# A change to a kernel

A Trainium2 kernel in raw Bass. Each change is traced through the code before it is run; then its result is given, and at the end why.

## The inputs

From the reference program:

~~~python
kernel_name = 'mk_gnn_resnorm_d2_gnn_r16_fe69d6'
_drawn_inputs = setup_inputs
def setup_inputs(seed: int=0):
    np.random.seed(seed)
    _w = jnp.asarray
    def _rec_inputs():
        import jax
        import jax.numpy as jnp
        _gk = jax.random.key(seed)
        x = -0.0004402 + 1 * jax.random.normal(jax.random.fold_in(_gk, 1), (6250, 16), jnp.float32)
        src = jax.random.randint(jax.random.fold_in(_gk, 2), (200000,), 0, 6250, jnp.int32)
        dst = jax.random.randint(jax.random.fold_in(_gk, 3), (200000,), 0, 6250, jnp.int32)
        _o = jnp.argsort(dst, stable=True)
        src = src[_o]
        dst = dst[_o]
        edge_attr_16 = -3.57403e-05 + 0.999761 * jax.random.normal(jax.random.fold_in(_gk, 12), (200000, 16), jnp.float32)
        return (x, src, dst, edge_attr_16)
    x, src, dst, edge_attr_16 = _rec_inputs()
    def _L0_gnn_setup():
        import jax, jax.numpy as jnp
        import numpy as np
        N_NODES = 1875
        N_EDGES = 18750
        IN_FEATS = 16
        OUT_FEATS = 16
        EDGE_DIM = 16
        key = jax.random.key(seed)
        ks = jax.random.split(key, 8)
        feat = jax.random.normal(ks[0], (N_NODES, IN_FEATS), dtype=jnp.float32)
        efeat = jax.random.normal(ks[1], (N_EDGES, EDGE_DIM), dtype=jnp.float32)
        W_msg = jax.random.normal(ks[2], (EDGE_DIM, IN_FEATS * OUT_FEATS), dtype=jnp.float32) * 0.1
        b_msg = jnp.zeros((IN_FEATS * OUT_FEATS,), dtype=jnp.float32)
        W_attn = jax.random.normal(ks[3], (EDGE_DIM, IN_FEATS * OUT_FEATS), dtype=jnp.float32) * 0.1
        b_attn = jnp.zeros((IN_FEATS * OUT_FEATS,), dtype=jnp.float32)
        src = jax.random.randint(ks[4], (N_EDGES,), 0, N_NODES, dtype=jnp.int32)
        dst = jax.random.randint(ks[5], (N_EDGES,), 0, N_NODES, dtype=jnp.int32)
        return {'feat': feat, 'efeat': efeat, 'W_msg': W_msg, 'b_msg': b_msg, 'W_attn': W_attn, 'b_attn': b_attn, 'src': src, 'dst': dst}
    _L0_gnn_all = _L0_gnn_setup()
    _L0_gnn_in = {k: v for k, v in _L0_gnn_all.items() if k in ('W_msg', 'b_msg', 'W_attn', 'b_attn')}
    del _L0_gnn_all
    def _L1_gnn_setup():
        import jax, jax.numpy as jnp
        import numpy as np
        N_NODES = 6250
        N_EDGES = 200000
        D_FEAT = 16
        key = jax.random.key(seed)
        k1, k2, k3 = jax.random.split(key, 3)
        x = jax.random.normal(k1, (N_NODES, D_FEAT), dtype=jnp.float32)
        edge_index = jax.random.randint(k2, (2, N_EDGES), 0, N_NODES, dtype=jnp.int64)
        edge_attr = jax.random.normal(k3, (N_EDGES, D_FEAT), dtype=jnp.float32)
        return {'x': x, 'edge_index': edge_index, 'edge_attr': edge_attr}
    _L1_gnn_all = _L1_gnn_setup()
    _L1_gnn_in = {k: v for k, v in _L1_gnn_all.items() if k in ()}
    del _L1_gnn_all
    return {'x': x, 'src': src, 'dst': dst, 'edge_attr_16': edge_attr_16, 'L0_gnn_W_msg': _L0_gnn_in['W_msg'], 'L0_gnn_b_msg': _L0_gnn_in['b_msg'], 'L0_gnn_W_attn': _L0_gnn_in['W_attn'], 'L0_gnn_b_attn': _L0_gnn_in['b_attn']}
def setup_inputs(seed=0):
    import zlib
    import numpy as np
    out = dict(_drawn_inputs(seed))
    spreads = {'L0_gnn_b_msg': (0.0, 0.1), 'L0_gnn_b_attn': (0.0, 0.1)}
    factors = {}
    for name, (base, spread) in spreads.items():
        noise = np.random.default_rng([zlib.crc32(name.encode()), seed]).standard_normal(out[name].shape)
        drawn = base * np.exp(spread * noise) if base else spread * noise
        out[name] = jnp.asarray(drawn.astype(out[name].dtype))
    for name, factor in factors.items():
        out[name] = (out[name] * factor).astype(out[name].dtype)
    return out
~~~

## The kernel

This version passes the check below. Parts that the changes do not touch are left out, as marked.

~~~python
import concourse.bass as bass
from concourse import mybir
from contextlib import ExitStack
import math
N = 6250
E = 200000
L = 8
NC = 49
NP = 128 * NC
EB = 512
NB = 391
EC = 1563
EP = 128 * EC
CH = 32
# ... lines 15 to 21 stand in the diff
DW = 640
MW = 640
ZROW = NR + RC
K = 100
# ... lines 26 to 30 left out
NQE = 4
def plan(upto):
    done, t = [-5, -1], 0
    while len(done) < NQ:
        if upto(t + 1) >= min(CH * (len(done) + 1), EC):
            done.append(t)
        else:
            t += 1
# ... lines 39 to 48 stand in the diff
BATCH = [(0, REST - 4), (REST - 4, REST - 2), (REST - 2, REST)]
DEG = [c + c % 2 for c in CAPS]
BINS = 64
LOB, HB = 21, 26
NBT = NB + 5
# ... lines 54 to 60 stand in the diff
    return min((s for s in ([8] * e + [6] * f for e in range(9) for f in range(4)) if sum(s) == d), key=len)
GRP, FIRST, LAST = [], [], []
for k in range(NC):
    FIRST.append(len(GRP))
    for a, n in enumerate(sizes(DEG[k])):
        GRP.append((k, sum(sizes(DEG[k])[:a]), n, a))
    LAST.append(len(GRP) - 1)
NGR = len(GRP)
# ... lines 69 to 74 left out
AT, OLD, at, held = [], [], 0, []
for g in range(NGR):
    n = GRP[g][2]
    if at + n > RING:
        at = 0
# ... lines 80 to 85 left out
while c < NGR:
    i = len(STEPS)
    cons = c if MADE.get(LAST[GRP[c][0]], i) < i else None
    spare = cons is not None and p < NGR and i % 12 == 6 and c + 1 < NGR and p > LAST[GRP[c + 1][0]]
    prod = p if not spare and p < NGR and (OLD[p] is None or USED.get(OLD[p], i) <= i - 2) else None
    STEPS.append((prod, cons))
    if prod is not None:
        MADE[p] = i
        p += 1
    if cons is not None:
# ... lines 96 to 102 stand in the diff
    k, n = GRP[g][0], GRP[g][2]
    if at + n > FR:
        at = 0
    over = [h for h, lo, m in held if lo < at + n and at < lo + m] + [LAST[k - 4]] * (k >= 4)
    held = [(h, lo, m) for h, lo, m in held if h not in over] + [(g, at, n)]
    FAT.append(at)
    FOLD.append(max(over) if over else None)
    at += n
SEGS = [[g] for g in range(LAST[0] + 1)]
# ... lines 112 to 123 left out
def gnn_kernel(nc, xt, dst, src, ea, eat, es, wc, cst, cst2, out):
    f32, bf16, i32 = mybir.dt.float32, mybir.dt.bfloat16, mybir.dt.int32
    ALU, ACT, AX = mybir.AluOpType, mybir.ActivationFunctionType, mybir.AxisListType
# ... lines 127 to 137 left out
    with ctx:
        def sb(name, shape, dt=f32):
            return ctx.enter_context(nc.sbuf_tensor(name, shape, dt))
        def sem(name):
            return ctx.enter_context(nc.semaphore(name))
        AR = sb("AR", [128, ARENA])
        def arena(lowest=0):
            used = [lowest]
            def take(shape, dt=f32):
                size = math.prod(shape[1:])
                words = size // 2 if dt == bf16 else size
                lo = used[0]
                used[0] += words + words % 2
                assert used[0] <= ARENA, used[0]
                x = AR[0:shape[0], lo:lo + words]
                x = x if dt == f32 else x.bitcast(dt)
                dims = "abcd"[:len(shape) - 1]
                if len(shape) > 2:
                    x = x.rearrange(f"p ({' '.join(dims)}) -> p {' '.join(dims)}", **dict(zip(dims, shape[1:])))
# ... lines 157 to 171 stand in the diff
        WD = prep([17, 512])
# ... lines 173 to 181 stand in the diff
        NB05, SCL, OFS, KKC = (CS2[:, 50 * x:50 * x + 50] for x in range(4))
        WWC, PADM, RPOS = CS2[:, 200:250], CS2[:, 250:299], CS2[:, 300:300 + NC]
# ... lines 184 to 204 stand in the diff
        QI = sb("QI", [128, 50], i32)
        EM = gen([128, 3, L * 512])
        BF = RH.rearrange("p c v k -> p (c v k)")[:, 0:4096].rearrange("p (b e) -> p b e", b=8)
        CB = sb("CB", [128, 50])
        SS = sb("SS", [128, 50])
        DG = sb("DG", [128, NC])
        T1 = gen([128, NC])
        TI = gen([128, NC], i32)
        TJ = gen([128, NC], i32)
# ... lines 214 to 278 left out
        SCR = [EMF[:, 4096 + QW * i:4096 + QW * i + QW] for i in range(16)]
# ... lines 280 to 285 left out
        XN = gen([128, NC, 16])
        Y = gen([128, NC, 16])
        Y2 = gen([128, NC, 16])
# ... lines 289 to 299 stand in the diff
        CM = reg([128, 2, NC])
        RRT = reg([128, 256])
        TPT = reg([128, 256])
        DNR = reg([128, 512])
        FT2 = reg([128, 2, 16])
        OUTR = reg([128, NC, 32])
        RCG = reg([128, NC])
# ... lines 307 to 317 stand in the diff
        STS = spare[:, 19 * NC:19 * NC + 3 * REST].rearrange("p (x c) -> p x c", c=REST)
        SSI = spare[:, 19 * NC:19 * NC + 3 * REST].bitcast(i32).rearrange("p (x c) -> p x c", c=REST)
        YS = CS[:, 128:128 + 16 * REST].rearrange("p (c w) -> p c w", w=16)
        SQS = YN[:, 0:REST, 0:16]
        YB = YN[:, :, 0:16]
        SUF = sb("SUF", [128, HB])
        CNTB = sb("CNTB", [128, HB])
        LASTP = sb("LASTP", [128, HB + 1])
        VIO = sb("VIO", [128, 1])
# ... lines 327 to 329 left out
        PX = ctx.enter_context(nc.psum_tensor("PX", [128, 3, 512], f32))
        PMB = PX[:, 0, :]
        PWF = PW[:, :, :].rearrange("p b x -> p (b x)")
        OH = PWF[:, 512:512 + HB * RK1].rearrange("p (b c) -> p b c", c=RK1)
        DGC, QFR, KF, PK, FE1 = (PWF[:, 1760 + RK1 * x:1760 + RK1 * x + RK1] for x in range(5))
        BASE = PWF[:, 2000:2000 + HB]
        PDN = PX[:, 1:3, :].rearrange("p b e -> p (b e)")
# ... lines 337 to 345 left out
        S = {n: sem(n) for n in names}
        d_xi = [sem(f"d_xi{i}") for i in range(2)]
        d_hg = [sem(f"d_hg{i}") for i in range(2)]
        d_ro = [sem(f"d_ro{i}") for i in range(2)]
        d_bl = [sem(f"d_bl{i}") for i in range(8)]
        d_rec = [sem(f"d_rec{i}") for i in range(4)]
        d_mk = [sem(f"d_mk{i}") for i in range(3)]
        d_lt = [sem(f"d_lt{i}") for i in range(3)]
        d_st = [sem(f"d_st{i}") for i in range(4)]
        d_dt = [sem(f"d_dt{i}") for i in range(2)]
        d_xe = [sem(f"d_xe{i}") for i in range(3)]
        d_ea = [sem(f"d_ea{i}") for i in range(2)]
# ... lines 358 to 363 stand in the diff
            finish(NT)
        def fork(eng, regular, general):
            over = eng.alloc_register(f"over_{eng.engine.value}")
# ... lines 367 to 372 left out
        def hg_sem(g):
            k, j0, n, a = GRP[g]
            return d_h0[a] if k == 0 else d_hl[a] if k == NC - 1 else d_h[k % 4]
# ... lines 376 to 380 left out
        def em(g, lo=0, hi=None):
            hi = GRP[g][2] if hi is None else hi
            return EMR[:, 512 * (AT[g] + lo):512 * (AT[g] + hi)]
        def feat(g, lo=0, hi=None):
# ... lines 385 to 390 left out
        def part(k, lo, hi):
# ... lines 392 to 398 left out
        def _(sp):
            sp.dma_start(FI[:, :], dst.rearrange("(b e) -> e b", e=EB)[0:1, 1:1 + NB],
                         allow_slow_non_contiguous=True).then_inc(S["d_f"], 16)
            sp.dma_start(CS[:, :], cst).then_inc(S["d_cs"], 16)
            sp.dma_start(WF[:, :], wc).then_inc(S["d_w"], 16)
            sp.dma_start(XL[:, :], xt[0:N, :].rearrange("(p c) w -> p (c w)", p=125)).then_inc(S["d_x"], 16)
            sp.dma_start(CS2[:, :], cst2).then_inc(S["d_c2"], 16)
            def features(q):
# ... lines 407 to 416 stand in the diff
            sp.wait_ge(S["v_w"], 2)
            sp.wait_ge(S["g_m"], 2)
            for k, part in enumerate((0, 0, 0, 1, 1, 2)):
                sp.dma_start(WS[16 * k:16 * k + 16, :], WH[0:16, part, :]).then_inc(S["d_w2"], 16)
# ... lines 421 to 423 left out
            for q in range(2, NQE):
                sp.wait_ge(S["a_sq"], q + 1)
                features(q)
            def regular():
                sp.wait_ge(S["d_y"], 16 * MAIN)
# ... lines 429 to 434 left out
                sp.dma_start(out[127 * NC:N, :].unsqueeze(0), XNN[127:128, 0:N - 127 * NC, :]).then_inc(S["d_out"], 16)
                sp.wait_ge(S["d_out"], 48)
                sp.wait_ge(S["d_ou"], 16 * REST)
            def general():
                sp.wait_ge(S["v_srch"], 1)
                sp.dma_start(SR[:, 0:CH * (NQ - 1)].rearrange("p (q c) -> p q c", c=CH),
                             src[0:4096 * (NQ - 1)].rearrange("(q p c) -> p q c", p=128, c=CH)).then_inc(S["d_sr"], 16)
# ... lines 442 to 486 left out
                def masks(t, nt, pace):
# ... lines 488 to 505 left out
                    if t == 8:
                        sp.dma_start(tiles[:, NS:RC, :], DI[:, :].unsqueeze(1).broadcast_to([128, RC - NS, DW])).then_inc(S["d_ini"], 16)
# ... lines 508 to 525 left out
                sp.dma_start(out[127 * NC:N, :].unsqueeze(0), Y2[127:128, 0:N - 127 * NC, :]).then_inc(S["d_out"], 16)
# ... lines 527 to 529 left out
        def _(g):
# ... lines 531 to 540 left out
            g.memset(NRM[:, :], 0.0).then_inc(S["g_m"], 1)
            g.memset(RAW[:, :], 0.0).then_inc(S["g_m"], 1)
            g.memset(OUTR[:, :, :], 0.0).then_inc(S["g_m"], 1)
            dv = dst.rearrange("(b e) -> b e", e=EB)
# ... lines 545 to 566 stand in the diff
                        g.wait_ge(S["v_sa"], k - 2)
# ... lines 568 to 579 stand in the diff
                            runs_of(k + 1)
                        gather(k, h)
                g.wait_ge(S["d_yz"], 16)
                def results(k):
                    g.wait_ge(S["a_out"], k + 1)
# ... lines 585 to 593 stand in the diff
                        results(k - 5)
                for k in range(MAIN, NC):
                    g.indirect_dma_start(YS[:, k - MAIN, :], None, xt, bass.IndirectOffsetOnAxis(ap=NODE[:, k:k + 1], axis=0))\
                     .then_inc(S["d_xg"], 16)
# ... lines 598 to 628 left out
                for b, (lo, hi) in enumerate(BATCH):
                    if hi < REST:
                        g.wait_ge(S["a_out"], MAIN + hi)
# ... lines 632 to 642 left out
            def general():
                for c in range(50):
# ... lines 645 to 647 left out
                    g.indirect_dma_start(BF[:, c % 8, :], None, dv,
                                         bass.IndirectOffsetOnAxis(ap=QI[:, c:c + 1], axis=0)).then_inc(d_bl[c % 8], 16)
# ... lines 650 to 660 left out
                def feats(c0, c1):
                    for c in range(c0, c1):
# ... lines 663 to 665 left out
                        g.indirect_dma_start(RB[:, q % 2, c % CH, 48:64], None, xt,
                                             bass.IndirectOffsetOnAxis(ap=SR[:, c:c + 1], axis=0)).then_inc(d_hg[q % 2], 16)
# ... lines 668 to 679 left out
                g.dma_start(NIDD[0:1].unsqueeze(0), SENT[:, 0:1]).then_inc(S["d_s1"], 16)
                g.dma_start(NIDD[NR + 1:NR + 2].unsqueeze(0), SENT[:, 1:2]).then_inc(S["d_s1"], 16)
# ... lines 682 to 694 left out
                def rows(t, cover):
# ... lines 696 to 702 left out
                    g.indirect_dma_start(REC[:, t % 4, :].bitcast(i32), None, RECD,
                                         bass.IndirectOffsetOnAxis(ap=E0[:, t:t + 1], axis=0)).then_inc(d_rec[t % 4], 16)
# ... lines 705 to 715 left out
                for c in range(NC):
# ... lines 717 to 720 left out
                    g.indirect_dma_start(DTT[:, q % 2, c % GC, :], None, DTD,
                                         bass.IndirectOffsetOnAxis(ap=GI[:, c:c + 1], axis=0)).then_inc(d_dt[q % 2], 16)
            fork(g, regular, general)
        @block.scalar
        def _(a):
# ... lines 726 to 731 left out
            a.activation(XL[:, :], XL[:, :], ACT.Square).then_inc(S["a_sq"], 1)
# ... lines 733 to 736 left out
                    a.wait_ge(S["p_sq"], q - 1)
                a.activation(SQ[:, q % 2, :, 0:n], EAL[:, q % 2, 0:16 * n].rearrange("p (w e) -> p w e", w=16), ACT.Square)\
                 .then_inc(S["a_sq"], 1)
# ... lines 740 to 752 stand in the diff
            squares(1)
            squares(2)
            squares(3)
            def regular():
                def evac(g):
                    n = GRP[g][2]
# ... lines 759 to 761 left out
                    a.activation(LT[:, g % 3, 0:128 * n], PTB[0:K, 0:128 * n], ACT.Copy).then_inc(S["a_T"], 1)
                def sums(k):
                    a.wait_ge(S["p_g"], LAST[k] + 1)
# ... lines 765 to 775 left out
                def first(k):
                    d = DEG[k]
                    a.wait_ge(S["v_ev"], k + 1)
                    if k >= 2:
                        a.wait_ge(S["p_T"], LAST[k - 2] + 1)
                    a.activation(part(k, 99, 100)[:, 1:d, :], VLD[:, 1:d].unsqueeze(2), ACT.Relu, bias=1.0, scale=-1.0).then_inc(S["a_p"], 1)
# ... lines 782 to 784 left out
                    a.activation(part(k, 80, 96), h, ACT.Copy).then_inc(S["a_p"], 1)
                def second(k):
                    a.wait_ge(S["v_x1"], k + 1)
                    if k >= 2:
                        a.wait_ge(S["p_T"], LAST[k - 2] + 1)
# ... lines 790 to 796 left out
                for i in range(NST + 1):
# ... lines 798 to 805 left out
                    if c is not None:
                        x, w, shift = weights(c)
                        a.wait_ge(S["v_M"], GRP[c][0] + 1)
                        if c >= 1:
                            a.wait_ge(S["v_gm"], 2 * c)
                        a.activation(half(w), x[:, 0:w, :], ACT.Exp, bias=shift).then_inc(S["a_x"], 1)
                        a.wait_ge(S["a_x"], 2 * c + 1)
                        a.activation(x, x, ACT.Exp, bias=shift).then_inc(S["a_exp"], 1)
# ... lines 814 to 825 left out
            def general():
# ... lines 827 to 832 left out
                def same(t):
# ... lines 834 to 837 left out
                    a.activation(U[:, t % 4, :], UA[:, :], ACT.Relu, bias=1.0, scale=-1.0).then_inc(S["a_u"], 1)
# ... lines 839 to 848 left out
                def sums(u):
# ... lines 850 to 852 left out
                    a.activation(DNS[:, u % 4, :], PDN[:, 0:DW], ACT.Copy).then_inc(S["a_dn"], 1)
# ... lines 854 to 899 left out
        def _(pe):
            pe.wait_ge(S["d_cs"], 16)
            pe.wait_ge(S["v_p"], 1)
            pe.matmul(PMB[:, 0:NB], ONE, FF[:, :], start=True, stop=True).then_inc(S["p_f"], 1)
# ... lines 904 to 921 left out
            pe.matmul(PMB[:, HB:2 * HB], ONES[:, :], CNTB[:, :], start=True, stop=True).then_inc(S["p_hist"], 1)
# ... lines 923 to 928 left out
            perm(2).then_inc(S["p_perm"], 1)
# ... lines 930 to 996 left out
            def general():
# ... lines 998 to 1003 left out
                pe.transpose(PMB[:, 0:4], CX[:, 0:128], CS[0:4, 0:4]).then_inc(S["p_y"], 1)
                pe.wait_ge(S["d_tl"], 64)
                for h in range(2):
                    for k, a in enumerate((TN[:, :, 1:129], TE, TC)):
                        b = (PMB, PDN)[h]
                        pe.transpose(b[:, 128 * k:128 * k + 120], a[:, h, :], CS[0:120, 0:120]).then_inc(S["p_t"], 1)
# ... lines 1010 to 1080 left out
                for h in range(2):
                    for c in range(5):
                        for k in range(2):
                            to = PMB[:, RC * (1 - k) + 120 * h:RC * (1 - k) + 120 * h + 120] if c == 4 else \
# ... lines 1085 to 1088 left out
                for h in range(2):
                    for c in range(5):
                        of = (SCR[12], SCR[13], SCR[14])[c // 2]
                        at = (RC * (c % 2) if c < 4 else 0) + 120 * h
# ... lines 1093 to 1096 left out
        def _(v):
            chain = [0]
            lk = ctx.enter_context(nc.semaphore("v_link"))
            def link(i):
                chain[0] += 1
                i.then_inc(lk, 1)
                v.wait_ge(lk, chain[0])
            v.wait_ge(S["d_f"], 16)
            v.tensor_copy(FF[:, :], FI[:, :]).then_inc(S["v_p"], 1)
# ... lines 1106 to 1108 left out
            link(v.tensor_scalar(JK[:, 0:NB], PMB[:, 0:NB], NVAL[:, 0:1], None, ALU.is_lt, ALU.add, accum_out=BC[:, 0:1]))
            v.tensor_copy(QI[:, 0:1], BC[:, 0:1]).then_inc(S["v_q0"], 1)
            v.tensor_copy(FB[:, :], PMB[:, 0:NB])
            v.wait_ge(S["a_w"], 1)
            v.tensor_tensor(WD[:, :], WF[:, :], WH[:, 0, :], ALU.subtract).then_inc(S["v_w"], 1)
# ... lines 1114 to 1142 stand in the diff
            link(v.tensor_tensor_scan(cumf, ohf, LASTP[:, 0:1].broadcast_to([128, HB * RK1]), 0.0, ALU.add, ALU.max))
            link(v.tensor_copy(LASTP[:, 1:HB + 1], CUM[:, :, RK1 - 1]))
            v.tensor_tensor(CNTB[:, :], LASTP[:, 1:HB + 1], LASTP[:, 0:HB], ALU.subtract).then_inc(S["v_hist"], 1)
            link(v.scalar_tensor_tensor(RAT[:, :], RAT[:, :], 2.0, KKC, ALU.mult, ALU.add))
# ... lines 1147 to 1156 stand in the diff
            link(v.tensor_copy(JK[:, 0:HB], total))
            link(v.tensor_tensor_scan(SUF[:, :][:, ::-1], JK[:, 0:HB][:, ::-1], JK[:, 0:HB][:, ::-1], 0.0, ALU.add, ALU.max))
            link(v.tensor_tensor(base, SUF[:, :], total, ALU.subtract))
            link(v.scalar_tensor_tensor(base, base, -1.0, LASTP[:, 0:HB], ALU.add, ALU.subtract))
            link(v.tensor_tensor(BASE, base, PMB[:, 0:HB], ALU.add))
            link(v.tensor_tensor(CUM, CUM, BASE.unsqueeze(2).broadcast_to([128, HB, RK1]), ALU.add))
# ... lines 1163 to 1169 stand in the diff
            link(v.scalar_tensor_tensor(QFR[:, :], KF[:, :], -128.0, RK[:, :], ALU.mult, ALU.add))
            def onehot(c0, c1):
                m = c1 - c0
                v.tensor_tensor(OHQ[:, c0:c1, :], QFR[:, c0:c1].unsqueeze(2).broadcast_to([128, m, 128]),
                                IOTA.unsqueeze(1).broadcast_to([128, m, 128]), ALU.is_equal)
                link(v.tensor_tensor(OHK[:, c0:c1, :], KF[:, c0:c1].unsqueeze(2).broadcast_to([128, m, NC]),
                                     RPOS.unsqueeze(1).broadcast_to([128, m, NC]), ALU.is_equal))
                for x, val in enumerate((PK, FE1)):
                    i = v.tensor_tensor(RH[:, c0:c1, x, :], OHK[:, c0:c1, :],
                                        val[:, c0:c1].unsqueeze(2).broadcast_to([128, m, NC]), ALU.mult)
                i.then_inc(S["v_perm"], 1)
            onehot(*CUTS[0])
# ... lines 1182 to 1187 stand in the diff
            v.tensor_reduce(NRM[:, 4:5], NRM[:, 0:NQE], AX.X, ALU.max).then_inc(S["v_nrm"], 1)
            link(v.tensor_tensor(JK[:, 128:128 + HB], SUF[:, :], CAPB, ALU.is_gt))
            link(v.tensor_reduce(VIO[:, :], JK[:, 128:128 + HB], AX.X, ALU.add))
            v.wait_ge(S["p_v"], 1)
            link(v.tensor_reduce(WV[:, :], PX[0:1, 2, :].rearrange("p (x q) -> p x q", x=4), AX.X, ALU.max))
            link(v.tensor_scalar(WID[:, 1:2], WV[:, 1:2], 1.0, WID[:, 2:3], ALU.max, ALU.mult))
            link(v.scalar_tensor_tensor(WID[:, 3:4], WV[:, 0:1], 1.0, WID[:, 1:2], ALU.add, ALU.mult))
            link(v.scalar_tensor_tensor(VIO[0:1, :], WID[:, 3:4], WIDE, VIO[0:1, :], ALU.is_gt, ALU.add))
            link(v.tensor_tensor(VIO[0:1, :], VIO[0:1, :], WV[:, 2:3], ALU.add))
# ... lines 1197 to 1213 stand in the diff
                    if k >= 2:
                        v.wait_ge(S["v_hm"], HMS[LAST[k - 2]])
                    if k >= 1:
                        v.wait_ge(S["a_p"], 4 * (k - 1) + 1)
                    link(v.tensor_scalar(VLD[:, 0:d], IOTA[:, 0:d], DEGR[:, k:k + 1], None, ALU.is_lt))
                    link(v.tensor_scalar(FLR2[:, k % 2, 0:d], VLD[:, 0:d], LOW, 1.0, ALU.mult, ALU.add))
                    v.wait_ge(d_xe[k % 3], 16 * (k // 3 + 1))
                    v.tensor_tensor(edge(k), edge(k), VLD[:, 0:d].unsqueeze(2).broadcast_to([128, d, 16]), ALU.mult)\
                     .then_inc(S["v_ev"], 1)
                def diff(k):
# ... lines 1224 to 1226 left out
                    v.tensor_tensor(RM[:, 0:DEG[k], :], edge(k), upper(edge(k)), ALU.subtract).then_inc(S["v_x1"], 1)
                def low(k):
                    v.wait_ge(S["v_x1"], k + 1)
                    if k >= 2:
                        v.wait_ge(S["p_T"], LAST[k - 2] + 1)
                    x = RM[:, 0:DEG[k], :]
                    v.tensor_tensor(part(k, 32, 48), x, upper(x), ALU.subtract).then_inc(S["v_x3"], 1)
                def floors(lo, hi):
                    k, j0 = GRP[lo][0:2]
                    for g in range(lo, hi):
                        v.wait_ge(hg_sem(g), hg_count(g))
# ... lines 1238 to 1243 left out
                def mult(s):
# ... lines 1245 to 1254 left out
                    v.tensor_tensor_reduce(em(g, j, j + 2).rearrange("p (x c) -> p x c", c=32), w, hb, 1.0, LOW, ALU.mult, ALU.max,
                                           accum_out=MXC[:, k % 2, x:x + 1]).then_inc(S["v_mult"], 1)
                def collapse(k):
                    n = FROM[LAST[k] + 1] - FROM[FIRST[k]]
                    v.wait_ge(S["v_mult"], FROM[LAST[k] + 1])
# ... lines 1260 to 1273 left out
                def mean(k):
                    v.wait_ge(S["v_ev"], k + 1)
                    v.tensor_reduce(OUTR[:, k, 16:32], edge(k).rearrange("p j i -> p i j"), AX.X, ALU.add).then_inc(S["v_sa"], 1)
                def weigh(k):
# ... lines 1278 to 1283 left out
                    v.tensor_reduce(FT2[:, k % 2, :], TPT.rearrange("p (i o) -> p o i", o=16), AX.X, ALU.add).then_inc(S["v_fin"], 1)
# ... lines 1285 to 1363 left out
                for i in range(NST):
# ... lines 1365 to 1379 left out
                    if nx is not None:
                        k = GRP[nx][0]
                        if k in (0, NC - 1):
                            floors(nx, nx + 1)
                        elif nx == FIRST[k]:
                            for seg in SEGS:
                                if GRP[seg[0]][0] == k:
# ... lines 1387 to 1393 stand in the diff
                            if p == FIRST[k] - 4:
                                low(k)
                            if p == FIRST[k] - 3:
# ... lines 1397 to 1400 left out
                            joined(FINS[i - 3])
                    if 0 <= i - NORMS < 14:
                        main(i - NORMS)
# ... lines 1404 to 1413 stand in the diff
                                             accum_out=BC[:, c:c + 1]))
                    s = slice(5 * g5, 5 * g5 + 5)
                    v.tensor_copy(QI[:, s], BC[:, s]).then_inc(S["v_q"], 1)
                for c in range(50):
                    v.wait_ge(d_bl[c % 8], 16 * (c // 8 + 1))
                    v.tensor_scalar(JK[:, :], BF[:, c % 8, :], NVAL[:, c:c + 1], None, ALU.is_lt, ALU.add,
                                    accum_out=CB[:, c:c + 1]).then_inc(S["v_blk"], 1)
                    v.wait_ge(S["v_blk"], c + 1)
                link(v.scalar_tensor_tensor(SS[:, :], BC[:, :], float(EB), CB[:, :], ALU.mult, ALU.add))
                link(v.tensor_scalar(SS[:, :], SS[:, :], float(-EB), None, ALU.add))
                link(v.tensor_tensor(DG[:, :], SS[:, 1:50], SS[:, 0:49], ALU.subtract))
                v.tensor_tensor(DG[:, :], DG[:, :], PADM, ALU.mult).then_inc(S["v_srch"], 1)
# ... lines 1426 to 1488 left out
                v.tensor_scalar(RCN[:, :], R1[:, :], float(L), 0.0, ALU.min, ALU.max).then_inc(S["v_rr"], 1)
# ... lines 1490 to 1492 left out
                v.scalar_tensor_tensor(RN[:, :], R3[:, :], float(N), F5[:, 0, :], ALU.mult, ALU.max).then_inc(S["v_rr"], 1)
# ... lines 1494 to 1507 left out
                v.tensor_tensor(FLT[:, :, 0:1], TN[:, :, 1:2], TN[:, :, 0:1], ALU.is_equal).then_inc(S["v_tr"], 1)
                v.tensor_tensor(FLT[:, :, 1:2], TN[:, :, 128:129], TN[:, :, 1:2], ALU.is_equal).then_inc(S["v_tr"], 1)
# ... lines 1510 to 1526 left out
                def feat(t):
# ... lines 1528 to 1531 left out
                    v.tensor_tensor(HM[:, t % 2, :].rearrange("p (j k) -> p j k", k=16), h,
                                    FLO[:, t, :].unsqueeze(2).broadcast_to([128, L, 16]), ALU.max).then_inc(S["v_hm"], 1)
                def edges(t):
# ... lines 1535 to 1537 left out
                    v.tensor_tensor(EV[:, t % 3, :].rearrange("p (j k) -> p j k", k=16), ef,
                                    VAL[:, t, :].unsqueeze(2).broadcast_to([128, L, 16]), ALU.mult).then_inc(S["v_ev"], 1)
# ... lines 1540 to 1547 left out
                def sub(t, h):
                    x = EM[:, t % 3, 2048 * h:2048 * h + 2048].rearrange("p (j i a o) -> p j i a o", j=L // 2, a=2, o=16)
                    mb = PMB[:, 256:512].rearrange("p (i o) -> p i o", o=16)
                    v.tensor_tensor(x[:, :, :, 0, :], x[:, :, :, 0, :], mb.unsqueeze(1).broadcast_to([128, L // 2, 16, 16]),
                                    ALU.subtract).then_inc(S["v_sub"], 1)
# ... lines 1553 to 1614 left out
                v.tensor_tensor(SCR[4], SCR[0], SCR[2], ALU.subtract).then_inc(S["v_ex"], 1)
                link(v.tensor_tensor(two(SCR[5]), RSH[:, :, 0:RC], two(SCR[2]), ALU.min))
                v.tensor_tensor(SCR[5], SCR[5], SCR[2], ALU.subtract).then_inc(S["v_ex"], 1)
# ... lines 1618 to 1620 left out
                v.tensor_tensor(two(SCR[6]), mf, two(SCR[1]), ALU.subtract).then_inc(S["v_ex"], 1)
                link(v.tensor_tensor(two(SCR[7]), RSH[:, :, 0:RC], two(SCR[1]), ALU.min))
                v.tensor_tensor(SCR[7], SCR[7], SCR[1], ALU.subtract).then_inc(S["v_ex"], 1)
# ... lines 1624 to 1639 left out
                for g in range(NG):
# ... lines 1641 to 1651 left out
                    v.scalar_tensor_tensor(TP, TP, 2.0, RR, ALU.subtract, ALU.mult).then_inc(S["v_e"], 1)
# ... lines 1653 to 1679 left out
def kernel(**inputs):
# ... lines 1681 to 1684 left out
    src, dst = np.asarray(inputs["src"]), np.asarray(inputs["dst"])
# ... lines 1686 to 1690 left out
    es = np.concatenate([np.concatenate([src.astype(np.int32)[:, None], ea.astype(np.float32).view(np.int32)], 1),
# ... lines 1692 to 1697 left out
    cst = np.zeros((128, 884), np.float32)
    p = np.arange(128)
    cst[:, 0:128] = np.eye(128)
    cst[:, 128:256] = p[:, None] < p[None, :]
    cst[127, 256] = 1
    cst[:, 257:307] = p[:, None] * NC + np.arange(50)
    cst[:, 307:547] = p[:, None] * RC + np.arange(RC)
    cst[:, 547:555] = np.arange(8)
    cst[0, 555:557] = -1, -2
# ... lines 1707 to 1712 stand in the diff
    cst2 = np.zeros((128, 352), np.float32)
    cst2[:, 0:50] = 0.5 - (p[:, None] * NC + c)
    cst2[:, 50:100] = np.where(act, -0.5, 1.0)
    cst2[:, 100:150] = 32 * c - half + np.where(act, half, 0.0) - EB
    cst2[:, 150:200] = np.where(act | (c == 0), 0.0, -2 * half)
    cst2[:, 200:250] = np.where(c == 0, 1.0, 4 * half * half)
    cst2[:, 300:300 + NC] = [-1] + RANKS
    cst2[:, 250:299] = p[:, None] * NC + np.arange(NC) < N
# ... lines 1721 to 1730 left out
~~~

## The check

Each version is built for the chip and then run in the instruction-level simulator with its race detector on. The run must end, and the outputs must be finite and agree with the reference within bounds. A version can fail by a data race, a semaphore race, a deadlock, NaN or inf, wrong values, a read of memory that it has not written, or a refusal by the build. The simulator fills memory that was never written with NaN and refuses most reads of bytes that still belong to an earlier tile.

## Change 1, to the kernel above

~~~diff
--- before.py
+++ after.py
@@ -15,7 +15,7 @@
 NQ = 49
 NT = 239
 NS = NT
-ARENA = 47878
+ARENA = 47824
 RC = 240
 NR = 128 * RC
 RW = 64
@@ -39,10 +39,11 @@
     cover = [max(q for q in range(NQ) if done[q] + 5 <= t) for t in range(RC)]
     return upto, {t: q for q, t in enumerate(done)}, cover
 FULL = plan(lambda t: min(EC, 64 + 8 * t))
-RCAPS = [56, 45, 43, 41, 40, 40, 39, 38, 38, 37, 37, 36, 36, 36, 35, 35, 34, 34, 34, 33, 33, 33, 33, 32, 32, 32, 31, 31, 31,
-         31, 30, 30, 30, 29, 29, 29, 28, 28, 28, 27, 27, 26, 26, 25, 25, 24, 23, 22]
+RCAPS = [56, 45, 43, 41, 40, 40, 39, 38, 38, 37, 37, 36, 36, 35, 35, 35, 34, 34, 34, 33, 33, 33, 32, 32, 32, 32, 31, 31, 31,
+         30, 30, 30, 30, 29, 29, 29, 28, 28, 28, 27, 27, 26, 26, 25, 25, 24, 23, 22]
 RANKS = [1, 2, 3, 4, 5, 0] + list(range(6, NC - 1))
-CAPS = [56] + [RCAPS[x] for x in RANKS]
+CAPS = [38] + [RCAPS[x] for x in RANKS]
+CAND = 8
 RK1 = NC - 1
 MAIN = NC - 13
 REST = NC - MAIN
@@ -54,7 +55,10 @@
 FAKE = 32 * (NP - N)
 HALF = [0] + [12 + math.ceil(5.5 * math.sqrt(32 * c)) for c in range(1, NC + 1)]
 WLO = max(h - 32 * c for c, h in enumerate(HALF))
-RUNW = WLO + 32 * NC + HALF[NC]
+CUTC = [1, CAND + 1, 28, NC + 1]
+RUNLO = [WLO + 32 * c - HALF[c] for c in CUTC[0:3]]
+RUNHI = [WLO + 32 * (c - 1) + HALF[c - 1] for c in CUTC[1:4]]
+PART = [sum(c >= x for x in CUTC[1:3]) for c in range(NC + 1)]
 BY_ACT = [c for c in range(1, NC + 1) if c % 5 in (2, 4)]
 BY_DVE = [c for c in range(1, NC + 1) if c not in BY_ACT]
 def sizes(d):
@@ -96,7 +100,6 @@
         USED[c] = i
         c += 1
 CUTS = [(0, 16), (16, 32), (32, RK1)]
-SOON = 6
 FR = 112
 FAT, FOLD, at, held = [], [], 0, []
 for g in range(NGR):
@@ -157,15 +160,13 @@
                 return x
             return take
         gen, reg = arena(), arena()
-        prep = arena(ARENA - 26348)
+        prep = arena(ARENA - 25496)
         CUM = prep([128, HB, RK1])
         KI = prep([128, RK1], i32)
         OHK = prep([128, RK1, NC])
         RH = prep([128, RK1, 2, NC])
         OHQ = prep([128, RK1, 128])
         ONES = prep([128, 128])
-        FI = prep([1, NB], i32)
-        FF = prep([1, NB])
         FB = prep([128, NB])
         JK = prep([128, 512])
         WF = prep([17, 512])
@@ -173,9 +174,9 @@
         FLW = prep([1, 512], bf16)
         WH = prep([17, 3, 512], bf16)
         WSQ = prep([17, 512])
-        XL = prep([125, 800])
         BK = prep([128, EB])
-        WRUN = prep([128, RUNW])
+        WRUN = [prep([128, hi - lo]) for lo, hi in zip(RUNLO, RUNHI)]
+        FI, FF = WRUN[1][0:1, 0:NB].bitcast(i32), WRUN[2][0:1, 0:NB]
         JK2 = prep([128, 512])
         JKA = prep([128, 2, 512])
         CS2 = prep([128, 352])
@@ -184,21 +185,30 @@
         RAW = prep([128, 50])
         RAT = prep([128, 50])
         E5 = prep([128, 1])
-        RI = prep([128, 1], i32)
+        RI = prep([128, 3], i32)
         R0 = prep([128, 1], i32)
+        SRC0 = prep([128, CAPS[0]], i32)
+        KEY, KT, HOT = (prep([128, CAND]) for _ in range(3))
+        KM, EC0 = (prep([128, 1]) for _ in range(2))
         RK = prep([128, RK1])
         WV = prep([1, 4])
         QE = EC // NQE + 1
-        chk = arena(16 * FR + 17 * DEG[0])
+        XLO = 16 * FR + 17 * max(DEG[0::3])
+        XL = arena(XLO)([125, 800])
+        chk = arena(XLO + 800)
         EAL = chk([128, 2, 16 * QE])
         SQ = chk([128, 2, 16, QE + 1], bf16)
         NRM = sb("NRM", [128, 8])
         WID = sb("WID", [1, 4])
+        SELN = sb("SELN", [128, 1])
+        SELD = sb("SELD", [128, 1])
+        E0I = sb("E0I", [128, NC], i32)
         CS = sb("CS", [128, 884])
         IDN, TRI, E127 = CS[:, 0:128], CS[:, 128:256], CS[:, 256:257]
         NVAL, RID, IO8 = CS[:, 257:307], CS[:, 307:547], CS[:, 547:555]
         SENT, ONE = CS[0:1, 555:557], CS[0:1, 557:685]
         IOTA, CAPB = CS[:, 692:820], CS[:, 820 + LOB:820 + LOB + HB]
+        KO = CS[:, 868:868 + CAND]
         IDB = sb("IDB", [128, 128], bf16)
         BC = sb("BC", [128, 50])
         QF = sb("QF", [128, 50])
@@ -289,11 +299,12 @@
         ST = gen([128, 4, NC])
         RCN2 = gen([128, NC])
         HGF = reg([128, 16 * FR])
-        roff = [0, DEG[0]]
-        xoff = [0, 17 * DEG[0], 17 * (DEG[0] + DEG[1])]
-        XE = reg([128, 17 * (DEG[0] + DEG[1] + DEG[2])], i32)
-        RM = reg([128, DEG[0], 16])
-        XP = reg([128, DEG[0] + DEG[1], K], bf16)
+        xtop = [max(DEG[b::3]) for b in range(3)]
+        roff = [0, max(DEG[0::2])]
+        xoff = [0, 17 * xtop[0], 17 * (xtop[0] + xtop[1])]
+        XE = reg([128, 17 * sum(xtop)], i32)
+        RM = reg([128, max(DEG), 16])
+        XP = reg([128, roff[1] + max(DEG[1::2]), K], bf16)
         VLD = reg([128, BINS])
         FLR2 = reg([128, 2, BINS])
         MXC = reg([128, 2, 28])
@@ -307,11 +318,10 @@
         DEGR = reg([128, NC])
         POS = reg([128, NC])
         NODE = reg([128, NC], i32)
-        E0I = reg([128, NC], i32)
         EMR = reg([128, RING * 512])
         PKI, DGI = (EMR[:, 64 * x:64 * x + NC].bitcast(i32) for x in range(2))
         YN = reg([128, NC, 32])
-        spare = XP[:, DEG[MAIN - 1]:DEG[0], :].rearrange("p j k -> p (j k)").bitcast(f32)
+        spare = XP[:, max(DEG[MAIN - 1:]):roff[1], :].rearrange("p j k -> p (j k)").bitcast(f32)
         XNN = spare[:, 0:16 * NC].rearrange("p (c w) -> p c w", w=16)
         STN = spare[:, 16 * NC:19 * NC].rearrange("p (x c) -> p x c", c=NC)
         STI = spare[:, 16 * NC:19 * NC].bitcast(i32).rearrange("p (x c) -> p x c", c=NC)
@@ -358,6 +368,7 @@
         d_h0 = [sem(f"d_h0_{a}") for a in range(LAST[0] + 1)]
         d_hl = [sem(f"d_hl{a}") for a in range(LAST[NC - 1] - FIRST[NC - 1] + 1)]
         d_h = [sem(f"d_h{i}") for i in range(4)]
+        d_wr = [S["d_wr"], sem("d_wa"), sem("d_wb")]
         def runs(step, finish):
             for t in range(NT + 1):
                 step(t, NT, FULL)
@@ -407,10 +418,10 @@
                 n = min(QE, EC - QE * q)
                 sp.dma_start(EAL[:, q % 2, 0:16 * n], eat[:, 16 * QE * q:16 * QE * q + 16 * n])\
                   .then_inc(d_ea[q % 2], 16)
-            sp.wait_ge(d_xe[0], 16)
+            sp.wait_ge(d_wr[0], 16)
+            features(0)
             sp.wait_ge(S["g_m"], 9)
             sp.dma_start(YD.rearrange("(p c) w -> p c w", c=NC), OUTR[:, :, :]).then_inc(S["d_yz"], 16)
-            features(0)
             sp.wait_ge(S["d_yz"], 16)
             features(1)
             sp.wait_ge(S["a_w"], 2)
@@ -545,22 +556,36 @@
             g.wait_ge(S["v_q0"], 1)
             g.indirect_dma_start(BK[:, :], None, dv, bass.IndirectOffsetOnAxis(ap=QI[:, 0:1], axis=0)).then_inc(S["d_b0"], 16)
             g.wait_ge(S["v_e0"], 1)
-            g.indirect_dma_start(XE[:, 0:17 * DEG[0]], None, es, bass.IndirectOffsetOnAxis(ap=R0[:, 0:1], axis=0)).then_inc(d_xe[0], 16)
+            def run_of(x):
+                g.indirect_dma_start(WRUN[x][:, :], None, dst.unsqueeze(1), bass.IndirectOffsetOnAxis(ap=RI[:, x:x + 1], axis=0))\
+                 .then_inc(d_wr[x], 16)
+            run_of(0)
+            run_of(1)
             g.wait_ge(S["v_e0"], 2)
-            g.indirect_dma_start(WRUN[:, :], None, dst.unsqueeze(1), bass.IndirectOffsetOnAxis(ap=RI[:, 0:1], axis=0))\
-             .then_inc(S["d_wr"], 16)
+            g.indirect_dma_start(SRC0[:, :], None, src.unsqueeze(1), bass.IndirectOffsetOnAxis(ap=R0[:, 0:1], axis=0)).then_inc(S["d_b0"], 16)
+            run_of(2)
             g.wait_ge(S["g_m"], 6)
             def gather(k, h):
                 j0, n = GRP[h][1:3]
                 for j in range(j0, min(j0 + n, CAPS[k])):
                     at = xoff[k % 3] + 17 * j
+                    node = SRC0[:, j:j + 1] if k == 0 else XE[:, at:at + 1]
                     g.indirect_dma_start(feat(h, j - j0, j - j0 + 1), None, xt,
-                                         bass.IndirectOffsetOnAxis(ap=XE[:, at:at + 1], axis=0)).then_inc(hg_sem(h), 16)
-            g.wait_ge(d_xe[0], 16)
-            for h in range(SOON):
+                                         bass.IndirectOffsetOnAxis(ap=node, axis=0)).then_inc(hg_sem(h), 16)
+            def edges_of(k, start):
+                lo = xoff[k % 3]
+                g.indirect_dma_start(XE[:, lo:lo + 17 * DEG[k]], None, es,
+                                     bass.IndirectOffsetOnAxis(ap=start, axis=0)).then_inc(d_xe[k % 3], 16)
+            g.wait_ge(S["d_b0"], 32)
+            gather(0, 0)
+            edges_of(0, R0[:, 0:1])
+            for h in range(1, LAST[0] + 1):
                 gather(0, h)
+            g.wait_ge(S["v_tab"], 1)
+            edges_of(1, E0I[:, 1:2])
+            g.wait_ge(d_xe[1], 16)
+            gather(1, FIRST[1])
             def regular():
-                g.wait_ge(S["v_tab"], 1)
                 def runs_of(k):
                     if k >= 3:
                         g.wait_ge(S["v_x1"], k - 2)
@@ -568,12 +593,10 @@
                         g.wait_ge(S["a_p"], 4 * (k - 3) + 3)
                         for h in range(FIRST[k - 3], LAST[k - 3] + 1):
                             g.wait_ge(hg_sem(h), hg_count(h))
-                    lo = xoff[k % 3]
-                    g.indirect_dma_start(XE[:, lo:lo + 17 * DEG[k]], None, es,
-                                         bass.IndirectOffsetOnAxis(ap=E0I[:, k:k + 1], axis=0)).then_inc(d_xe[k % 3], 16)
+                    edges_of(k, E0I[:, k:k + 1])
                 def feats(k):
                     g.wait_ge(d_xe[k % 3], 16 * (k // 3 + 1))
-                    for h in range(FIRST[k], LAST[k] + 1):
+                    for h in range(FIRST[k] + (k == 1), LAST[k] + 1):
                         if FOLD[h] is not None:
                             g.wait_ge(S["v_mult"], FROM[FOLD[h] + 1])
                         if h == FIRST[k] + 1 and k + 1 < NC:
@@ -585,9 +608,6 @@
                     g.wait_ge(S["v_sa"], k + 1)
                     g.indirect_dma_start(YD, bass.IndirectOffsetOnAxis(ap=NODE[:, k:k + 1], axis=0), OUTR[:, k, :], None)\
                      .then_inc(S["d_y"], 16)
-                runs_of(1)
-                for h in range(SOON, LAST[0] + 1):
-                    gather(0, h)
                 for k in range(1, NC):
                     feats(k)
                     if 5 <= k < MAIN + 5:
@@ -740,13 +760,14 @@
             def counts(lo, hi):
                 for x in range(lo, hi):
                     c = BY_ACT[x]
+                    if x == 0 or PART[c] != PART[BY_ACT[x - 1]]:
+                        a.wait_ge(d_wr[PART[c]], 16)
                     if x >= 2:
                         a.wait_ge(S["a_c"], x - 1)
-                    at = WLO + 32 * c - HALF[c]
-                    a.activation(JKA[:, x % 2, 0:2 * HALF[c]], WRUN[:, at:at + 2 * HALF[c]], ACT.Sign, bias=NB05[:, c:c + 1],
+                    at = WLO + 32 * c - HALF[c] - RUNLO[PART[c]]
+                    a.activation(JKA[:, x % 2, 0:2 * HALF[c]], WRUN[PART[c]][:, at:at + 2 * HALF[c]], ACT.Sign, bias=NB05[:, c:c + 1],
                                  accum_out=RAW[:, c:c + 1]).then_inc(S["a_c"], 1)
             a.wait_ge(S["d_c2"], 16)
-            a.wait_ge(S["d_wr"], 16)
             a.wait_ge(S["g_m"], 8)
             counts(0, len(BY_ACT))
             squares(0)
@@ -1114,29 +1135,62 @@
             v.wait_ge(S["d_b0"], 16)
             link(v.tensor_scalar(JK[:, :], BK[:, :], NVAL[:, 0:1], None, ALU.is_lt, ALU.add, accum_out=CB[:, 0:1]))
             link(v.scalar_tensor_tensor(E5[:, :], BC[:, 0:1], float(EB), CB[:, 0:1], ALU.mult, ALU.add))
-            v.tensor_scalar(R0[:, :], E5[:, :], float(-EB), None, ALU.add).then_inc(S["v_e0"], 1)
-            v.tensor_scalar(RI[:, :], E5[:, :], float(-WLO), None, ALU.add).then_inc(S["v_e0"], 1)
+            for x in range(3):
+                i = v.tensor_scalar(RI[:, x:x + 1], E5[:, :], float(RUNLO[x] - WLO), None, ALU.add)
+            i.then_inc(S["v_e0"], 1)
             v.wait_ge(S["a_w"], 2)
             v.tensor_tensor(WH[:, 2, :], WD[:, :], WH[:, 1, :], ALU.subtract).then_inc(S["v_w"], 1)
+            def counts(part):
+                v.wait_ge(d_wr[part], 16)
+                for x, c in enumerate(BY_DVE):
+                    if PART[c] == part:
+                        if x >= 2:
+                            v.wait_ge(S["v_c"], x - 1)
+                        at = WLO + 32 * c - HALF[c] - RUNLO[part]
+                        v.tensor_scalar((JK, JK2)[x % 2][:, 0:2 * HALF[c]], WRUN[part][:, at:at + 2 * HALF[c]], NVAL[:, c:c + 1], None,
+                                        ALU.is_lt, ALU.add, accum_out=RAW[:, c:c + 1]).then_inc(S["v_c"], 1)
+            v.wait_ge(S["d_c2"], 16)
             v.wait_ge(S["g_m"], 8)
+            counts(0)
+            v.wait_ge(S["v_c"], sum(c <= CAND for c in BY_DVE))
+            v.wait_ge(S["a_c"], sum(c <= CAND for c in BY_ACT))
+            M = CAND + 1
+            link(v.tensor_tensor(RAT[:, 0:M], RAW[:, 0:M], SCL[:, 0:M], ALU.mult))
+            link(v.scalar_tensor_tensor(SS[:, 0:M], RAT[:, 0:M], E5[:, 0:1], OFS[:, 0:M], ALU.add, ALU.add))
+            link(v.tensor_tensor(DG[:, 0:CAND], SS[:, 1:M], SS[:, 0:CAND], ALU.subtract))
+            link(v.scalar_tensor_tensor(KT[:, :], DG[:, 0:CAND], float(CAND), KO, ALU.mult, ALU.add))
+            link(v.scalar_tensor_tensor(KEY[:, :], DG[:, 0:CAND], float(CAPS[0]), KT[:, :], ALU.is_le, ALU.mult))
+            link(v.tensor_reduce(KM[:, :], KEY[:, :], AX.X, ALU.max))
+            link(v.tensor_scalar(HOT[:, :], KEY[:, :], KM[:, 0:1], None, ALU.is_equal))
+            def chosen(of, to):
+                link(v.tensor_tensor(KT[:, :], HOT[:, :], of, ALU.mult))
+                link(v.tensor_reduce(to, KT[:, :], AX.X, ALU.add))
+            chosen(SS[:, 0:CAND], EC0[:, :])
+            v.tensor_scalar(R0[:, :], EC0[:, :], float(E), None, ALU.min).then_inc(S["v_e0"], 1)
+            chosen(DG[:, 0:CAND], SELD[:, :])
+            chosen(NVAL[:, 0:CAND], SELN[:, :])
             v.wait_ge(S["p_c"], 1)
             v.tensor_reduce(WID[:, 2:3], PX[0:1, 2, :], AX.X, ALU.max)
             v.wait_ge(S["a_sq"], 2)
             link(v.tensor_reduce(NRM[0:125, 5:6], XL[:, :], AX.X, ALU.max))
-            v.wait_ge(S["d_c2"], 16)
-            v.wait_ge(S["d_wr"], 16)
-            for x, c in enumerate(BY_DVE):
-                if x >= 2:
-                    v.wait_ge(S["v_c"], x - 1)
-                at = WLO + 32 * c - HALF[c]
-                v.tensor_scalar((JK, JK2)[x % 2][:, 0:2 * HALF[c]], WRUN[:, at:at + 2 * HALF[c]], NVAL[:, c:c + 1], None,
-                                ALU.is_lt, ALU.add, accum_out=RAW[:, c:c + 1]).then_inc(S["v_c"], 1)
+            C1 = CAND - 1
+            def swapped(of, to):
+                link(v.scalar_tensor_tensor(KT[:, 1:CAND], of[:, 1:CAND], of[:, 0:1], HOT[:, 1:CAND], ALU.subtract, ALU.mult))
+                link(v.tensor_tensor(to, of[:, 1:CAND], KT[:, 1:CAND], ALU.subtract))
+            swapped(SS, FE1[:, 0:C1])
+            swapped(NVAL, PK[:, 0:C1])
+            swapped(DG, KEY[:, 0:C1])
+            link(v.tensor_scalar(DGC[:, 0:C1], KEY[:, 0:C1], float(LOB), float(LOB + HB - 1), ALU.max, ALU.min))
+            link(v.tensor_scalar(KEY[:, 0:C1], KEY[:, 0:C1], 63.0, None, ALU.min))
+            link(v.scalar_tensor_tensor(PK[:, 0:C1], PK[:, 0:C1], 64.0, KEY[:, 0:C1], ALU.mult, ALU.add))
+            counts(1)
+            counts(2)
             v.wait_ge(S["v_c"], len(BY_DVE))
             v.wait_ge(S["a_c"], len(BY_ACT))
             link(v.tensor_tensor(RAT[:, :], RAW[:, :], SCL, ALU.mult))
             link(v.scalar_tensor_tensor(SS[:, :], RAT[:, :], E5[:, 0:1], OFS, ALU.add, ALU.add))
             link(v.tensor_tensor(DG[:, :], SS[:, 1:50], SS[:, 0:49], ALU.subtract))
-            link(v.tensor_scalar(DGC[:, :], DG[:, 1:NC], float(LOB), float(LOB + HB - 1), ALU.max, ALU.min))
+            link(v.tensor_scalar(DGC[:, C1:RK1], DG[:, CAND:NC], float(LOB), float(LOB + HB - 1), ALU.max, ALU.min))
             link(v.tensor_tensor(OH, DGC[:, :].unsqueeze(1).broadcast_to([128, HB, RK1]),
                                  IOTA[:, LOB:LOB + HB].unsqueeze(2).broadcast_to([128, HB, RK1]), ALU.is_equal))
             ohf, cumf = (x.rearrange("p b c -> p (b c)") for x in (OH, CUM))
@@ -1147,10 +1201,11 @@
             link(v.tensor_tensor(RAT[:, :], RAT[:, :], RAT[:, :], ALU.mult))
             link(v.tensor_tensor(RAT[:, :], RAT[:, :], WWC, ALU.is_ge))
             link(v.tensor_reduce(NRM[:, 6:7], RAT[:, :], AX.X, ALU.max))
-            link(v.tensor_scalar(JK[:, 0:NC], DG[:, :], float(CAPS[0]), None, ALU.is_gt))
-            link(v.tensor_reduce(NRM[:, 7:8], JK[:, 0:NC], AX.X, ALU.max))
-            link(v.tensor_scalar(JK[:, 128:128 + RK1], DG[:, 1:NC], 63.0, None, ALU.min))
-            link(v.scalar_tensor_tensor(PK[:, :], NVAL[:, 1:NC], 64.0, JK[:, 128:128 + RK1], ALU.mult, ALU.add))
+            link(v.tensor_scalar(JK[:, NC:NC + 1], KM[:, :], 0.5, None, ALU.is_lt))
+            link(v.tensor_scalar(JK[:, 0:NC], DG[:, :], float(RCAPS[0]), None, ALU.is_gt))
+            link(v.tensor_reduce(NRM[:, 7:8], JK[:, 0:NC + 1], AX.X, ALU.max))
+            link(v.tensor_scalar(JK[:, 128:128 + NC - CAND], DG[:, CAND:NC], 63.0, None, ALU.min))
+            link(v.scalar_tensor_tensor(PK[:, C1:RK1], NVAL[:, CAND:NC], 64.0, JK[:, 128:128 + NC - CAND], ALU.mult, ALU.add))
             v.wait_ge(S["p_hist"], 1)
             total = PMB[:, HB:2 * HB]
             base = JK[:, 256:256 + HB]
@@ -1163,7 +1218,7 @@
             link(v.tensor_tensor(CUM, CUM, OH, ALU.mult))
             v.tensor_reduce(RK[:, :], CUM.rearrange("p b c -> p c b"), AX.X, ALU.add).then_inc(S["v_hist"], 1)
             v.wait_ge(S["v_hist"], 2)
-            link(v.tensor_copy(FE1, SS[:, 1:NC]))
+            link(v.tensor_copy(FE1[:, C1:RK1], SS[:, CAND:NC]))
             link(v.tensor_copy(KI[:, :], RK[:, :]))
             link(v.tensor_scalar(KI[:, :], KI[:, :], 7, None, ALU.logical_shift_right))
             link(v.tensor_copy(KF[:, :], KI[:, :]))
@@ -1182,6 +1237,9 @@
             onehot(*CUTS[1])
             onehot(*CUTS[2])
             for q in range(NQE):
+                if q == NQE - 1:
+                    v.wait_ge(S["p_perm"], 1)
+                    v.tensor_scalar(E0I[:, :], PDN[:, NC:2 * NC], float(E + FAKE), None, ALU.min).then_inc(S["v_tab"], 1)
                 v.wait_ge(S["p_sq"], q + 1)
                 i = v.tensor_reduce(NRM[:, q:q + 1], PW[:, q, 0:min(QE, EC - QE * q)], AX.X, ALU.max)
             link(i)
@@ -1197,17 +1255,14 @@
             v.tensor_tensor(TOT[:, :], VIO[0:1, :], WV[:, 3:4], ALU.add).then_inc(S["v_tot"], 1)
             common = chain[0]
             def regular():
-                v.wait_ge(S["p_perm"], 1)
-                v.tensor_copy(E0I, PDN[:, NC:2 * NC]).then_inc(S["v_tab"], 1)
                 v.memset(XP[:, :, 96:99], 1.0).then_inc(S["v_xm"], 1)
                 v.memset(XP[:, 0:roff[1] + 1:roff[1], 99], 0.0).then_inc(S["v_xm"], 1)
                 link(v.tensor_copy(PKI, PDN[:, 0:NC]))
                 link(v.tensor_scalar(DGI, PKI, 63, None, ALU.bitwise_and))
                 link(v.tensor_copy(DEGR, DGI))
-                link(v.tensor_copy(DEGR[:, 0:1], DG[:, 0:1]))
+                link(v.tensor_copy(DEGR[:, 0:1], SELD[:, :]))
                 link(v.tensor_scalar(NODE, PKI, 6, None, ALU.logical_shift_right))
-                link(v.tensor_copy(NODE[:, 0:1], NVAL[:, 0:1]))
-                v.wait_ge(S["v_tab"], 1)
+                link(v.tensor_copy(NODE[:, 0:1], SELN[:, :]))
                 v.tensor_scalar(POS, DEGR, 0.0, None, ALU.is_gt)
                 def valid(k):
                     d = DEG[k]
@@ -1387,7 +1442,7 @@
                                     floors(seg[0], seg[-1] + 1)
                     if p is not None:
                         for k in range(1, NC):
-                            if p == FIRST[k] - 6:
+                            if p == max(FIRST[k] - 6, 0):
                                 valid(k)
                             if p == FIRST[k] - 5:
                                 diff(k)
@@ -1404,10 +1459,11 @@
                 last_batch()
             def general():
                 chain[0] = common
-                v.wait_ge(S["p_perm"], 1)
-                v.wait_ge(d_xe[0], 16)
-                for h in range(SOON):
+                for b in range(2):
+                    v.wait_ge(d_xe[b], 16)
+                for h in range(LAST[0] + 1):
                     v.wait_ge(hg_sem(h), hg_count(h))
+                v.wait_ge(hg_sem(FIRST[1]), 16 * GRP[FIRST[1]][2])
                 for g5 in range(10):
                     for c in range(5 * g5, 5 * g5 + 5):
                         link(v.tensor_scalar(JK[:, 0:NB], FB[:, :], NVAL[:, c:c + 1], None, ALU.is_lt, ALU.add,
@@ -1707,6 +1763,7 @@
     cst[0, 557:685] = 1
     cst[:, 692:820] = p[None, :]
     cst[:, 820:884] = [128 * sum(c >= d for c in RCAPS) for d in range(BINS)]
+    cst[:, 868:868 + CAND] = CAND - np.arange(CAND)
     c = np.arange(50)
     half = np.array(HALF, np.float32)
     act = np.isin(c, BY_ACT)
~~~

### Trace

1. The diff in order.
 - `ARENA` 47878→47824. `RCAPS` retuned, `CAPS[0]` 56→38, `CAND = 8`.
 - `RUNW` becomes `CUTC/RUNLO/RUNHI/PART`. `SOON` goes.
 - `prep` start moves. `FI/FF` alias `WRUN[1]/WRUN[2]`. `XL` moves to `XLO`, with `EAL/SQ` behind it.
 - New `SRC0, KEY, KT, HOT, KM, EC0`, and `SELN/SELD/E0I` as `sb`. `KO` sits in `CS[:,868:876]`.
 - `XE/RM/XP/spare` sizes become maxima.
 - `d_wr` becomes three semaphores.
 - SP: `features(0)` waits `d_wr[0]`.
 - GpSimd: three runs, `SRC0`, and the first edges and gathers of k=1 before the fork.
 - ScalarE: waits per part.
 - VectorE: early selection of slot 0, swapped columns, `E0I` in the `NRM` loop, `valid` at `max(FIRST[k]-6, 0)`, more waits in `general`.
 - Host: `KO` values.

2. Constants. `RCAPS` has 29+19 = 48 entries, as `RANKS` needs. DEG = 38, 46, 44, 42, 40, 40, 56, ... so `xtop` = [56, 46, 44] and `roff[1]` = 56; `XE`, `RM` and `XP` keep their old sizes. `CAPB` reads 841..866, and `KO` starts at 868. No clash.

3. Run windows. HALF[1]=44, HALF[8]=100, HALF[9]=106, HALF[27]=174, HALF[28]=177, HALF[49]=230, WLO=12.
 - RUNLO = 0, 194, 731; RUNHI = 368, 1050, 1810.
 - c=8: 12+256-100 = 168, up to 368, in part 0. c=9 starts at 0 of part 1. c=49 ends at 1810-731 = 1079, the width of part 2.
 - The start index `E5 + RUNLO - WLO` agrees with the old `E5 - WLO` for offset 0. All inside.

4. Arena. XLO = 1792+952 = 2744; XL ends at 3544; EAL adds 12512 (16056); SQ adds 6272 (22328). `prep` starts at 47824-25496 = 22328, an exact fit. The printed `prep` pieces sum to about 23018 words against 24040 before; slack goes from 2308 to 2478, so unseen pieces still fit. `reg` loses the 50 words of `E0I` while ARENA loses 54, and outside it 51 words are added; the totals of `reg`, `gen` and SBUF cannot be formed from the printed lines.

5. Does a run overwrite `FI` or `FF` while still needed? `FI` is read by VectorE's copy, `FF` by the PE matmul that incs `p_f`. `run_of(1)` waits `v_e0`≥1, which follows VectorE's use of the `PMB` result and `d_b0`. `run_of(2)` waits for 2. The `p_f` wait lies in left-out lines 1106-1108, which the diff does not alter. Ordered.

6. `RI` gets three writes and only the last incs. VectorE is strict FIFO in the Trainium skill's PSUM page, and increments fire on completion of the engine instruction; `onehot` signals several writes the same way. Columns 0 and 1 are finished by then.

7. Semaphores. `d_b0`: `BK` gives 16, and VectorE waits 16 before it can raise `v_e0` to 2; only then is `SRC0` issued, giving 32 for GpSimd. `d_wr[0..2]` receive 16 each, once. `v_e0` still ends at 2. No wait can be met by the wrong increment.

8. Circular wait? ScalarE does c=2,4,7 (part 0), then waits `d_wr[1]`, already issued with part 0. VectorE's counts(0) gives `v_c`=5 (c=1,3,5,6,8), and `a_c`≥3 is met. Then `R0`, `v_e0`=2, `run_of(2)`. GpSimd later waits `v_tab`, which needs `p_perm` and `p_sq`≥3; neither needs GpSimd after its run DMAs and memsets. No cycle there.

9. Selection. KEY = (DG≤38)·(8·DG+KO), KO = 8..1: distinct, since 8(d+1)+1 > 8d+8. One HOT column. `chosen` gives EC0, SELD and SELN. `swapped` replaces column i by of[i]-(of[i]-of[0])·HOT, putting column 0 in the chosen place. Widths: 7 early columns, then `DG[:,8:49]` is 41, total 48. RAW column 0 was zeroed (`g_m`≥8). No candidate: KM<0.5 sets `NRM[:,7]`, R0 is clamped to E. Values agree with DEGR[0], NODE[0] and CAPS[0]=38.

10. PSUM operands. `FE1, PK, DGC` lie in bank 3 of `PW`, written fp32. Each new instruction has at most one PSUM tensor input (`PK` with `KEY` in SBUF). PK and FE1 are written earlier than before and must survive: OH covers 512..1759, BASE 2000..2025, PK starts at 1904. The q=3 square product would overwrite bank 3, yet it must already follow `onehot`, because OH and PK were there before. PE lines are left out; nothing printed puts an earlier write there.

11. Riskiest access: `edges_of(1)` writes XE slot 1 at word 2744, length 17·46 = 782, wholly within XL's 800 words. XL's last reader is the `NRM[0:125, 5:6]` reduce, linked before `v_tab`; the ScalarE Square precedes it through `a_sq`≥2. EAL starts at 3544 and slot 1 ends at 3526, so even EAL is untouched. Slot 0 takes 646 words from 1792, ending before XL.

12. `gather(1, FIRST[1])`: FIRST[1]=5, `feat` at ring columns 38..45, FOLD None, after `d_xe[1]`≥16. Eight DMAs give 128, which is what `general` waits. `feats(1)` starts at FIRST+1 and still calls `runs_of(2)`, so totals on `d_h[1]` are unchanged.

13. `E0I`: PDN columns 49..97 lie in PX bank 1; `p_perm` is waited first, and all three `onehot` calls come before. `regular` and `general` drop their own waits because this one precedes both. `general` waits both `d_xe` and every early gather before reuse of the arena.

14. Pacing. LAST[0]=4, so FIRST[1]-6 = -1; `max(...,0)` puts `valid(1)` at p=0 ahead of `diff(1)`, also at 0. `low(1)` falls at 1. It waits `a_p`≥1 from `first(0)`. ScalarE's pacing, lines 798-805, is left out.

15. No printed line yields a fault. The riskiest access is slot 1 over XL, closed by `a_sq`≥2 and the linked reduce before `v_tab`. The forecast is a pass; the residue is SBUF room and the unprinted ScalarE pacing.

Verdict before the run: it passes the check (chance of passing: 80 in 100).

### Result

The version passed the check. It also gave the right result on a Trainium2 chip.

## Why change 1 passed

A near version failed with a data race:

~~~text
RaceCondition: Single-core race (core 0)
WRITE(AR) without proper synchronization with prior op WRITE(AR) which is Activation instruction #26, but this WRITE is only synchronized with Activation instructions through #24.
Prior Instruction I-15694 : ACT Activation wait:S[d_ea1]>=16 out=[dt.bfloat16@AR_set+38384:[[95648, 128], [392, 16], [1, 391]]] in=[dt.float32@AR_set+9800:[[47824, 128], [1, 6256]], 0, 1, 0] func=ActivationFunctionType.Square  update:S[a_sq]++1
[cut]
~~~

From that version to this one:

~~~diff
--- before.py
+++ after.py
@@ -161,5 +161,5 @@
             return take
         gen, reg = arena(), arena()
-        prep = arena(ARENA - 25524)
+        prep = arena(ARENA - 25496)
         CUM = prep([128, HB, RK1])
         KI = prep([128, RK1], i32)
@@ -1443,5 +1443,5 @@
                     if p is not None:
                         for k in range(1, NC):
-                            if p == FIRST[k] - 6:
+                            if p == max(FIRST[k] - 6, 0):
                                 valid(k)
                             if p == FIRST[k] - 5:
~~~

The tightest place is an arena boundary. `XLO` is 16·112 + 17·56 = 2744, so `XL` ends at word 3544, `EAL` at 16056 and `SQ` at 22328. `prep = arena(ARENA - 25496)` starts at 47824 − 25496 = 22328, exactly where `SQ` stops, so `CUM` (first in `prep`) begins on the next word.

The near version had `ARENA - 25524`, a start of 22300. `CUM` then shared its first 28 words with the tail of `SQ`. The message fits: the prior write is the ScalarE Square to bf16 offset 38384, which is word 19192, the second half of `SQ`; its last element, 38384 + 15·392 + 390 = 44654, is word 22327. The later write is cut off; likely it is VectorE's scan into `CUM`. It was ordered only through Activation instruction #24, while the Square is #26. VectorE waits for `a_c`, which comes before the squares, so nothing orders the pair. Disjoint words remove the need for an order. The rule comes from the message: two unordered writes to the same bytes are a race.

The other differing line keeps a second point right. With `CAPS[0]` at 38, slot 0 has five pieces, so FIRST[1] − 6 is −1 and `valid(1)` would never be emitted without `max(FIRST[k] - 6, 0)`; a stall on `v_ev` is likely.

The trace in hindsight. The forecast was right. Step 4 decided it: SQ ends at 22328 and `prep` begins there, "an exact fit", the boundary the near version missed by 28 words; the recount of 23018 and 2478 also holds. Step 14 caught the `max(..., 0)` case.

Step 14 is false in "It waits `a_p`≥1", said after `low(1)`: that wait stands in `valid`, while `low` waits `v_x1`≥2 for k=1.

Steps 5, 10 and 14 rested on left-out lines (the `p_f` wait, the PE's square order, the ScalarE pacing), and step 4 could not total `reg`, `gen` or SBUF; the simulator pass and the chip's right result settle those for the runs made.

To carry over. When buffers move between hand-laid arenas that share one SBUF tensor, add up each arena's end in words against the next one's start, and check engine order only where they overlap. When a size at the head of a schedule shrinks, test each trigger of the form FIRST minus a constant for a negative index.
